# A change to a kernel

A Trainium2 kernel in raw Bass. Each change is traced through the code before it is run; then its result is given, and at the end why.

## The inputs

From the reference program:

~~~python
kernel_name = 'mk_vit_tower_cls_d1_tok_img768_r4_0b9cc5'
~~~

The reference program's inputs, by name, type and shape:

~~~text
x: float32 [16, 3, 96, 96]
cls_tok: float32 [1, 1, 192]
L0_tok_ln_gamma: float32 [3840]
L0_tok_ln_beta: float32 [3840]
L0_tok_W: float32 [192, 3840]
L0_tok_b: float32 [192]
L0_attn_wq: float32 [192, 192]
L0_attn_wk: float32 [192, 192]
L0_attn_wv: float32 [192, 192]
L0_attn_wo: float32 [192, 192]
L0_ffn_Wg: float32 [8, 192]
L0_ffn_bg: float32 [8]
L0_ffn_Wqkv: float32 [576, 192]
L0_ffn_bqkv: float32 [576]
L0_ffn_Wproj: float32 [192, 192]
L0_ffn_bproj: float32 [192]
L0_ffn_A: float32 [8, 16, 192]
L0_ffn_ba: float32 [8, 16]
L0_ffn_Bm: float32 [8, 576, 16]
L0_ffn_bb: float32 [8, 576]
~~~

## The kernel

This version passes the check below. Parts that the changes do not touch are left out, as marked.

~~~python
from contextlib import ExitStack
import concourse.bass as bass
from concourse import mybir
from concourse.alu_op_type import AluOpType as ALU
F32 = mybir.dt.float32
F32R = mybir.dt.float32r
BF16 = mybir.dt.bfloat16
U32 = mybir.dt.uint32
ACT = mybir.ActivationFunctionType
AX_X = mybir.AxisListType.X
P = 128
IMG = 16
CH = 3
GRID = 6
ROWS = 2 * GRID
WINS = GRID + 1
NPATCH = GRID * GRID
SEQ = NPATCH + 1
DIM = 192
HEADS = 12
HD = DIM // HEADS
EXP = 8
RANK = 16
TILES = IMG // 2
SLOT = 64
PDIM = 16 * 16 * 5 * CH
LN_EPS = 1e-5
LIN = DIM + EXP + 1
KB = DIM - P + EXP + 1
HCELLS = IMG // 2 * ROWS * WINS
HALF = IMG // 2 * NPATCH
PAIR = 4 * HD
SMAX_SCALE = HD ** -0.5
C_ID = 0
C_SELW = C_ID + P
C_SELB = C_SELW + P
C_STACK = C_SELB + P
C_COS = C_STACK + 64
C_SIN = C_COS + HD
C_TOK = C_SIN + HD
C_NTOK = C_TOK + 1
C_ONE = C_NTOK + 1
C_W0 = C_ONE + 1
C_W1 = C_W0 + 1
C_SELS = C_W1 + 1
C_IOTA = C_SELS + 2
C_HALF = C_IOTA + EXP
C_MEAN = C_HALF + TILES
C_MASK = C_MEAN + 1
C_N = C_MASK + 6 * SEQ
L_QKV1 = 0
L_O1 = L_QKV1 + 2 * 3 * DIM
L_QKV2 = L_O1 + 2 * DIM
L_AR = L_QKV2 + 3 * 3 * DIM
L_P2 = L_AR + 2 * (P + EXP)
L_BAR = L_P2 + 2 * DIM
L_BP = L_BAR + P + EXP
L_N = L_BP + DIM
def vit_tower(nc, x, tokw, tokgb, lnb, cls, lw, con, out):
    with ExitStack() as ctx:
        def sb(name, shape, dt=F32):
            return ctx.enter_context(nc.sbuf_tensor(name, shape, dt))
        def sem(name):
            return ctx.enter_context(nc.semaphore(name))
# ... lines 65 to 70 left out
        wg = sb("wg", [P, 2, 10, DIM])
        ws = sb("ws", [P, CH, 8, 3 * P], F32R)
        gb = sb("gb", [P, CH * 10, 2])
        brow = sb("brow", [1, DIM + P])
        clsT = sb("clsT", [P, 2])
        cn = sb("cn", [P, C_N])
        mk = sb("mk", [P, P + 6 * SEQ], BF16)
        lws = sb("lws", [P, L_N])
        eT = sb("eT", [P, 2, TILES, P])
        rows = sb("rows", [P, DIM])
        wmean = sb("wmean", [P, DIM])
        stT = sb("stT", [P, TILES, P])
        bmrep = sb("bmrep", [P, DIM])
# ... lines 84 to 92 left out
        hal = sb("hal", [P, P + EXP])
        rt = sb("rt", [P, 8, EXP])
        rti = sb("rti", [P, EXP], U32)
        hw = sb("hw", [P, P])
        rc = win[:, 0, 0:2].rearrange("p a (g d) -> p (a g) d", d=HD)
        rs = win[:, 0, 2:4].rearrange("p a (g d) -> p (a g) d", d=HD)
        qr = sb("qr", [P, 2, 24, 32])
        vs = sb("vs", [P, 2, HEADS, 32])
        qT = sb("qT", [P, 2, 3, P])
        kT = sb("kT", [P, 2, 3, P])
        pr = sb("pr", [P, 6, 2, SLOT])
        mx = sb("mx", [P, HEADS])
        pT = sb("pT", [P, 6, 2, SLOT])
        rec = sb("rec", [P, 2, HEADS])
        oT = sb("oT", [P, 2, P])
        pso = ctx.enter_context(nc.psum_tensor("pso", [P, 2, 512], F32))
        ppt = ctx.enter_context(nc.psum_tensor("ppt", [P, 2, 512], F32))
        bank = [pso[:, 0, :], pso[:, 1, :], ppt[:, 0, :], ppt[:, 1, :]]
        bank += [ctx.enter_context(nc.psum_tensor(f"bank{i}", [P, 512], F32)) for i in range(4, 8)]
        ident = cn[:, C_ID:C_ID + P]
        identb = mk[:, 0:P]
        maskb = mk[:, P:P + 6 * SEQ]
        d_x = [[sem(f"d_x{c}_first"), sem(f"d_x{c}_rest")] for c in range(CH)]
        d_w = [[sem(f"d_w{c}_outer"), sem(f"d_w{c}_centre")] for c in range(CH)]
        d_gb, d_cn, d_misc, d_lw, d_out = sem("d_gb"), sem("d_cn"), sem("d_misc"), sem("d_lw"), sem("d_out")
        v_fill = sem("v_fill")
        v_wg = sem("v_wg")
        v_xl = sem("v_xl")
# ... lines 121 to 127 left out
        v_mv = sem("v_mv")
        v_xn = sem("v_xn")
        v_rope = sem("v_rope")
        g_qr = sem("g_qr")
        g_bias = sem("g_bias")
        a_kt = sem("a_kt")
        a_qr = sem("a_qr")
        v_p = sem("v_p")
# ... lines 136 to 144 left out
        a_xt = sem("a_xt")
        a_v = sem("a_v")
# ... lines 147 to 152 left out
        g_fill = sem("g_fill")
# ... lines 154 to 169 left out
        p_o = sem("p_o")
        p_pr = sem("p_pr")
        p_ar = sem("p_ar")
        p_hw = sem("p_hw")
        block = ctx.enter_context(nc.Block())
        UNITS = 2 * TILES
        def cells_of(h):
            return slice(h * HCELLS, (h + 1) * HCELLS)
        def x_bank(u):
            return bank[7 if u < TILES else 4]
        @block.sync
        def _(sp):
            sp.dma_start(gb[:], tokgb).then_inc(d_gb, 16)
            for c in range(CH):
# ... lines 184 to 188 left out
                if c == 1:
                    sp.dma_start(cn[:], con).then_inc(d_cn, 16)
            sp.dma_start(brow[:], lnb).then_inc(d_misc, 16)
            sp.dma_start(clsT[:], cls).then_inc(d_misc, 16)
# ... lines 193 to 196 left out
            sp.wait_ge(d_out, 16 * TILES)
        @block.gpsimd
        def _(pool):
            nc.gpsimd.memset(qr[:], 0.0).then_inc(g_fill, 1)
            nc.gpsimd.memset(pr[:], 0.0).then_inc(g_fill, 1)
            nc.gpsimd.memset(pT[:], 0.0).then_inc(g_fill, 1)
            nc.gpsimd.memset(vs[:], 0.0).then_inc(g_fill, 1)
            nc.gpsimd.memset(xn[:], 1.0).then_inc(g_fill, 1)
            pool.wait_ge(d_cn, 16)
            nc.gpsimd.tensor_copy(mk[:, 0:P], cn[:, C_ID:C_ID + P])
            nc.gpsimd.tensor_copy(mk[:, P:P + 6 * SEQ], cn[:, C_MASK:C_N]).then_inc(g_fill, 1)
            for c in range(2):
                for h in range(2):
                    pool.wait_ge(d_x[c][h], 16)
            nc.gpsimd.tensor_tensor(xsum[:], xin[:, 0], xin[:, 1], ALU.add).then_inc(g_sum, 1)
            pool.wait_ge(a_sq, 2)
            nc.gpsimd.tensor_tensor(xsq[:, 1], xsq[:, 0], xsq[:, 1], ALU.add).then_inc(g_sum, 1)
            for h in range(2):
                pool.wait_ge(d_x[2][h], 16)
            pool.wait_ge(g_sum, 1)
            nc.gpsimd.tensor_tensor(xsum[:], xsum[:], xin[:, 2], ALU.add).then_inc(g_sum, 1)
            pool.wait_ge(a_sq, 3)
            pool.wait_ge(g_sum, 2)
            nc.gpsimd.tensor_tensor(xsq[:, 1], xsq[:, 1], xsq[:, 0], ALU.add).then_inc(g_sum, 1)
            pool.wait_ge(v_var, 1)
            nc.gpsimd.tensor_tensor(st[:, 3, :], st[:, 2, :], cn[:, C_HALF:C_HALF + TILES], ALU.pow).then_inc(g_rstd0, 1)
            def root(u):
                pool.wait_ge(v_mv, u + 1)
                if u >= 2:
                    pool.wait_ge(v_xn, u - 1)
                nc.gpsimd.tensor_tensor(mv[:, u % 2, 3:4], mv[:, u % 2, 2:3], cn[:, C_HALF:C_HALF + 1],
                                        ALU.pow).then_inc(g_rstd, 1)
            def rotate(u):
                h = HD // 2
                pool.wait_ge(v_rope, u + 1)
                if u >= 2:
                    pool.wait_ge(p_kt, u - 1)
                nc.gpsimd.tensor_tensor(qr[:, u % 2, :, 0:h], rc[:, :, 0:h], rs[:, :, h:HD], ALU.subtract)
                nc.gpsimd.tensor_tensor(qr[:, u % 2, :, h:HD], rc[:, :, h:HD], rs[:, :, 0:h], ALU.add).then_inc(g_qr, 1)
            def add_bias(u):
                pool.wait_ge(v_xn, u + 1)
                pool.wait_ge(d_lw, 16)
                nc.gpsimd.tensor_tensor(hid[:, u % TILES, :], hid[:, u % TILES, :], lws[:, L_BP:L_BP + DIM],
                                        ALU.add).then_inc(g_bias, 1)
            root(0)
            for u in range(UNITS):
# ... lines 243 to 249 left out
        def _(act):
            for h in range(2):
                act.dma_start(xin[:, 0, cells_of(h)], x[:, 0, cells_of(h)]).then_inc(d_x[0][h], 16)
            def x_high(c):
                for h in range(2):
                    cells = cells_of(h)
                    act.wait_ge(d_x[c][h], 16)
                    nc.scalar.activation(xh[:, c, cells], xin[:, c, cells], ACT.Copy).then_inc(a_xh, 1)
            def w_high(c, part):
                k = slice(4 * part, 4 * part + 4)
                act.wait_ge(v_wg, 2 * c + part + 1)
                nc.scalar.activation(ws[:, c, k, 0:P], wg[:, c % 2, k, 0:P], ACT.Copy)
                nc.scalar.activation(ws[:, c, k, 2 * P:2 * P + 64], wg[:, c % 2, k, P:DIM], ACT.Copy).then_inc(a_wh, 1)
            def square(c):
                if c == 2:
                    act.wait_ge(g_sum, 2)
                nc.scalar.activation(xsq[:, c % 2], xin[:, c], ACT.Square).then_inc(a_sq, 1)
# ... lines 267 to 277 left out
            for i in range(2):
                nc.scalar.activation(
                    stT[:, 4 * i:4 * i + 4, :].rearrange("p t (s q) -> p t s q", s=2)[:, :, :, 0:NPATCH],
                    bank[5 + i][:, 0:HALF].rearrange("p (t s q) -> p t s q", t=4, s=2), ACT.Copy).then_inc(a_stT, 1)
            def embed_evac(i):
                act.wait_ge(p_emb, i + 1)
                nc.scalar.activation(
                    eT[:, 0, 4 * i:4 * i + 4, :].rearrange("p t (s q) -> p t s q", s=2)[:, :, :, 0:NPATCH],
                    bank[2 * i][:, 0:HALF].rearrange("p (t s q) -> p t s q", t=4, s=2), ACT.Copy).then_inc(a_eT, 1)
            def xt_evac(u):
                act.wait_ge(p_xt, u + 1)
                if u >= 1:
                    act.wait_ge(p_v, u)
                b = x_bank(u)
                nc.scalar.activation(xT[0:64, 1, :], b[0:64, P:2 * P], ACT.Copy)
                nc.scalar.activation(xT[:, 0, :], b[:, 0:P], ACT.Copy).then_inc(a_xt, 1)
            def router_exp(u):
                act.wait_ge(v_lg, u - TILES + 1)
                nc.scalar.activation(rt[:, 2, :], rt[:, 1, :], ACT.Exp, accum_out=rt[:, 3, 0:1]).then_inc(a_re, 1)
            def hw_evac(u):
                act.wait_ge(p_hw, u - TILES + 1)
                nc.scalar.activation(xwT[0:KB, :], bank[5][0:KB, P:2 * P], ACT.Copy)
                nc.scalar.activation(hwT[:], bank[5][:, 0:P], ACT.Copy).then_inc(a_hw, 1)
            def qr_evac(u):
                act.wait_ge(p_qk, u + 1)
                act.wait_ge(p_kt, u - 1)
                nc.scalar.activation(qr[:, u % 2, :, 0:HD], bank[6][:, 0:2 * DIM].rearrange("p (g d) -> p g d", d=HD),
                                     ACT.Copy).then_inc(a_qr, 1)
            def v_evac(u):
                act.wait_ge(g_fill, 4)
                act.wait_ge(p_v, u + 1)
                if u >= 2:
                    act.wait_ge(p_o, u - 1)
                v = vs[:, u % 2].rearrange("p (n s) d -> p n (s d)", s=2)
                for s in range(2):
                    at = s * (32 + HD)
                    e = nc.scalar.activation(v[:, :, at:at + HD], bank[7][:, 0:DIM].rearrange(
                        "p (n s d) -> p n s d", s=2, d=HD)[:, :, s, :], ACT.Copy)
                e.then_inc(a_v, 1)
            def qkt_evac(u):
                act.wait_ge(p_qt, u + 1)
                if u >= 2:
                    act.wait_ge(p_s, u - 1)
                nc.scalar.activation(qT[:, u % 2].rearrange("p b t -> p (b t)"), bank[5][:, 0:3 * P],
                                     ACT.Copy).then_inc(a_qt, 1)
                act.wait_ge(p_kt, u + 1)
                nc.scalar.activation(kT[:, u % 2].rearrange("p b t -> p (b t)"), bank[6][:, 0:3 * P],
                                     ACT.Copy).then_inc(a_kt, 1)
            def exps(u):
                act.wait_ge(v_p, u + 1)
                nc.scalar.activation(pr[:, :, :, 0:SEQ], pr[:, :, :, 0:SEQ], ACT.Exp, scale=SMAX_SCALE).then_inc(a_e, 1)
            def pt_evac(u):
                act.wait_ge(g_fill, 3)
                act.wait_ge(p_pt, u + 1)
                if u >= 1:
                    act.wait_ge(p_o, u)
                nc.scalar.activation(pT[:].rearrange("p (y b) s q -> p y (b s) q", y=2)[:, :, :, 0:SEQ],
                                     ppt[:, :, 0:3 * P].rearrange("p y (g q) -> p y g q", q=SLOT)[:, :, :, 0:SEQ],
                                     ACT.Copy).then_inc(a_pt, 1)
            def o_evac(u):
                act.wait_ge(p_o, u + 1)
                if u >= 1:
                    act.wait_ge(p_pr, u)
                for k, n in ((0, P), (1, 64)):
                    e = nc.scalar.activation(oT[0:n, k, :].rearrange("p (i q) -> p i q", i=2),
                                             ppt[0:n, :, SLOT * k:SLOT * k + SLOT], ACT.Copy)
                e.then_inc(a_ot, 1)
            embed_evac(0)
# ... lines 346 to 368 left out
        def _(dve):
            made = [0]
            def mark(ins):
                ins.then_inc(v_self, 1)
                made[0] += 1
                return made[0]
            def after(n):
                dve.wait_ge(v_self, n)
# ... lines 377 to 397 left out
            def w_low(c, part):
                k = slice(4 * part, 4 * part + 4)
                dve.wait_ge(a_wh, 2 * c + part + 1)
                nc.vector.tensor_tensor(ws[:, c, k, P:2 * P], wg[:, c % 2, k, 0:P], ws[:, c, k, 0:P].bitcast(F32),
                                        ALU.subtract)
                nc.vector.tensor_tensor(ws[:, c, k, 2 * P + 64:3 * P], wg[:, c % 2, k, P:DIM],
                                        ws[:, c, k, 2 * P:2 * P + 64].bitcast(F32), ALU.subtract).then_inc(v_wl, 1)
            def x_low(c):
                dve.wait_ge(a_xh, 2 * c + 2)
                nc.vector.tensor_tensor(xl[:, c], xin[:, c], xh[:, c].bitcast(F32), ALU.subtract).then_inc(v_xl, 1)
            w_scale(0, 0)
            nc.vector.memset(eT[:, 0], 0.0).then_inc(v_fill, 1)
# ... lines 410 to 435 left out
            after(m)
            nc.vector.tensor_scalar(st[:, 2, :], st[:, 5, :], 0.0, LN_EPS, ALU.max, ALU.add).then_inc(v_var, 1)
            def embed_low(i):
                dve.wait_ge(p_emb, i + 1)
                nc.vector.tensor_copy(cl[:, 1, 4 * i:4 * i + 4, :, 0:NPATCH],
                                      bank[2 * i + 1][:, 0:HALF].rearrange("p (t s q) -> p t s q", t=4, s=2)).then_inc(v_eT, 1)
# ... lines 442 to 447 left out
            def token(u):
                dve.wait_ge(p_ht, u + 1)
                m = mark(nc.vector.scalar_tensor_tensor(hid[:, u, :], bank[5][:, 0:DIM], st[:, 6, u:u + 1],
                                                        bmrep[:], ALU.mult, ALU.add))
                after(m)
            def stats(u):
                if u >= TILES:
                    dve.wait_ge(v_h, u - TILES + 1)
                m = mark(nc.vector.bn_stats(bns[:, u % 2, :], hid[:, u % TILES, :]))
                after(m)
                m = mark(nc.vector.bn_aggr(mv[:, u % 2, 0:2], bns[:, u % 2, :]))
                after(m)
                nc.vector.tensor_scalar(mv[:, u % 2, 2:3], mv[:, u % 2, 1:2], LN_EPS, None, ALU.add).then_inc(v_mv, 1)
            def normalise(u):
                if u == 0:
                    dve.wait_ge(g_fill, 5)
                dve.wait_ge(g_rstd, u + 1)
                if u >= 2:
                    dve.wait_ge(p_xt, u - 1)
                if u >= TILES + 2:
                    dve.wait_ge(p_hw, u - TILES - 1)
                nc.vector.tensor_scalar(xn[:, u % 2, 0:DIM], hid[:, u % TILES, :], mv[:, u % 2, 0:1],
                                        mv[:, u % 2, 3:4], ALU.subtract, ALU.mult).then_inc(v_xn, 1)
            def rope(u):
                if u == 0:
                    dve.wait_ge(g_fill, 1)
                else:
                    dve.wait_ge(g_qr, u)
                dve.wait_ge(p_qk, u + 1)
                src = bank[6][:, 0:2 * DIM].rearrange("p (g d) -> p g d", d=HD)
                cos = cn[:, C_COS:C_COS + HD].unsqueeze(1).to_broadcast([P, 24, HD])
                sin = cn[:, C_SIN:C_SIN + HD].unsqueeze(1).to_broadcast([P, 24, HD])
                nc.vector.tensor_tensor(rc, src, cos, ALU.mult)
                nc.vector.tensor_tensor(rs, src, sin, ALU.mult).then_inc(v_rope, 1)
            def softmax_shift(u):
                dve.wait_ge(g_fill, 2)
                dve.wait_ge(p_s, u + 1)
                if u >= 1:
                    dve.wait_ge(p_pt, u)
                s = pso[:, :, 0:6 * SEQ].rearrange("p y (g k) -> p y g k", k=SEQ)
                m = mark(nc.vector.tensor_reduce(mx[:].rearrange("p (y g) -> p y g", y=2), s, AX_X, ALU.max))
                after(m)
                nc.vector.tensor_tensor(
                    pr[:].rearrange("p (y b) i k -> p y (b i) k", y=2)[:, :, :, 0:SEQ], s,
                    mx[:].rearrange("p (y g) -> p y g", y=2).unsqueeze(3).to_broadcast([P, 2, 6, SEQ]),
                    ALU.subtract).then_inc(v_p, 1)
            def divide(u):
                dve.wait_ge(a_e, u + 1)
                e = pr[:, :, :, 0:SEQ].rearrange("p g i k -> p (g i) k")
                m = mark(nc.vector.tensor_reduce(rec[:, 0, :], e, AX_X, ALU.add))
                after(m)
                m = mark(nc.vector.reciprocal(rec[:, 1, :], rec[:, 0, :]))
                after(m)
                nc.vector.tensor_tensor(e, e, rec[:, 1, :].unsqueeze(2).to_broadcast([P, HEADS, SEQ]),
                                        ALU.mult).then_inc(v_pn, 1)
            def residual(u):
                t = u % TILES
                dve.wait_ge(p_pr, u + 1)
                if u >= TILES:
                    dve.wait_ge(g_bias, u - TILES + 1)
                nc.vector.tensor_tensor(hid[:, t, :], hid[:, t, :], bank[4][:, 0:DIM],
                                        ALU.add).then_inc(v_h, 1)
            def router(u):
                n = u - TILES
# ... lines 512 to 519 left out
                after(m)
                nc.vector.tensor_scalar(rt[:, 1, :], lg, rt[:, 0, 0:1], None, ALU.subtract).then_inc(v_lg, 1)
                m = mark(nc.vector.max_index(rti[:], rt[:, 0, :], lg))
                after(m)
# ... lines 524 to 565 left out
        def _(pe):
            xhv = xh[:].rearrange("p c (i r m) -> p c i r m", r=ROWS, m=WINS)
            xlv = xl[:].rearrange("p c (i r m) -> p c i r m", r=ROWS, m=WINS)
            def cells(a):
                i0, i1 = (1, GRID) if a == 0 else (0, GRID - 1) if a == 3 else (0, GRID)
                r0 = 2 * i0 - 1 + a
                return i0, i1, slice(r0, r0 + 2 * (i1 - i0) - 1, 2)
            def moving(v, a, half, ih):
                return v[:, 8 * ih:8 * ih + 8, cells(a)[2], half:half + GRID]
            def patches(b, a):
                i0, i1, _ = cells(a)
                return b[:, 0:HALF].rearrange("p (n i j) -> p n i j", i=GRID, j=GRID)[:, :, i0:i1, :]
            pe.wait_ge(v_fill, 1)
            pe.wait_ge(d_gb, 16)
            def row_sums(c):
                pe.wait_ge(d_w[c][0], 16)
                pe.wait_ge(d_w[c][1], 16)
                for k in range(10):
                    n = 10 * c + k
                    g = n % 4
                    mm = pe.matmul(bank[4][32 * g:32 * g + 2, 0:DIM], gb[:, n, :], win[:, c, k, :],
                                   start=(n < 4), stop=(n >= CH * 10 - 4), tile_position=(0, 32 * g))
                return mm
            HIGH = ((0, xhv, 0),)
            X_LOW = ((0, xlv, 0),)
            W_LOW = ((2, xhv, 1), (2, xlv, 1), (1, xhv, 0))
            def windows(c, k, ih, passes):
                kind, a2, half = k // 4, (k // 2) % 2, k % 2
                a = 1 + a2 if kind == 1 else 3 * a2
                for part, v, b0 in passes:
                    opens = c == 0 and k == 0 and v is xhv and part != 1
                    closes = c == CH - 1 and k == 7 and (part == 1 or (part == 2 and v is xlv))
                    mm = pe.matmul(patches(bank[2 * ih + b0], a), ws[:, c, k, part * P:(part + 1) * P],
                                   moving(v[:, c], a, half, ih), start=opens, stop=closes, skip_group_check=True)
                return mm
            def wait_high(c, part):
                pe.wait_ge(a_xh, 2 * c + 2)
                pe.wait_ge(a_wh, 2 * c + part + 1)
            def wait_low(c, part):
                pe.wait_ge(v_xl, c + 1)
                pe.wait_ge(v_wl, 2 * c + part + 1)
# ... lines 607 to 620 left out
            for c in range(2):
# ... lines 622 to 629 left out
                mm = row_sums(c + 1)
            mm.then_inc(p_rows, 1)
            pe.wait_ge(v_fill, 2)
            pe.wait_ge(g_sum, 4)
            planes = [v.rearrange("p (i r m) -> p i r m", r=ROWS, m=WINS) for v in (xsum[:], xsq[:, 1])]
            for n, a in enumerate((1, 0, 3, 2)):
                for ih in range(2):
                    for g in range(4):
                        half = g % 2
                        w = C_ONE if a in (0, 3) else C_W0 + half
                        mm = pe.matmul(patches(bank[5 + ih][32 * g:32 * g + 1, :], a), cn[:, w:w + 1],
                                       moving(planes[g // 2], a, half, ih), start=(n == 0), stop=(n == 3),
                                       tile_position=(0, 32 * g))
            mm.then_inc(p_st, 1)
            def last_channel(ks, ih):
                for k in ks:
                    wait_high(2, k // 4)
                    wait_low(2, k // 4)
                    mm = windows(2, k, ih, HIGH + X_LOW + W_LOW)
                return mm
# ... lines 650 to 655 left out
            pe.matmul(bank[4][:, DIM:2 * DIM], brow[:, DIM:DIM + P], brow[:, 0:DIM],
                      start=False, stop=True).then_inc(p_rep, 1)
            last_channel(range(2, 3), 0)
            pe.wait_ge(a_stT, 2)
            for t in range(TILES):
                mm = pe.matmul(bank[6][:, 2 * t:2 * t + 2], stT[:, t, :], cn[:, C_SELS:C_SELS + 2], start=True, stop=True)
            mm.then_inc(p_sp, 1)
            last_channel(range(3, 8), 0).then_inc(p_emb, 1)
            def embed_token(u):
                pe.wait_ge(a_eT, 1 + u // 4)
                pe.wait_ge(v_eT, 1 + u // 4)
                if u >= 2:
                    pe.wait_ge(a_qt, u - 1)
                pe.transpose(bank[5][:, 0:P], eT[:, 0, u, :], ident)
                pe.matmul(bank[5][:, P:DIM], eT[:, 1, u, :], cn[:, C_STACK:C_STACK + 64], start=False, stop=False,
                          skip_group_check=True)
                pe.matmul(bank[5][:, 0:DIM], stT[:, u, :], wmean[:], start=False, stop=True,
                          skip_group_check=True).then_inc(p_ht, 1)
            def x_transpose(u):
                pe.wait_ge(v_xn, u + 1)
                if u >= TILES:
                    pe.wait_ge(v_h, u - 2)
                elif u >= 1:
                    pe.wait_ge(a_v, u)
                b = x_bank(u)
                pe.transpose(b[:, 0:P], xn[:, u % 2, 0:P], ident)
                pe.transpose(b[0:64, P:2 * P], xn[:, u % 2, P:DIM], ident).then_inc(p_xt, 1)
            def qk_rotary(u):
                w = lws[:, L_QKV1:L_O1].rearrange("p (k n) -> p k n", k=2)
                pe.wait_ge(a_xt, u + 1)
                if u >= 1:
                    pe.wait_ge(a_kt, u)
                else:
                    pe.wait_ge(v_var, 1)
                pe.matmul(bank[6][:, 0:2 * DIM], xT[:, 0, :], w[:, 0, 0:2 * DIM], start=True, stop=False)
                pe.matmul(bank[6][:, 0:2 * DIM], xT[0:64, 1, :], w[0:64, 1, 0:2 * DIM],
                          start=False, stop=True).then_inc(p_qk, 1)
            def values(u):
                w = lws[:, L_QKV1:L_O1].rearrange("p (k n) -> p k n", k=2)
                if u >= 1:
                    pe.wait_ge(a_v, u)
                pe.matmul(bank[7][:, 0:DIM], xT[:, 0, :], w[:, 0, 2 * DIM:3 * DIM], start=True, stop=False)
                pe.matmul(bank[7][:, 0:DIM], xT[0:64, 1, :], w[0:64, 1, 2 * DIM:3 * DIM],
                          start=False, stop=True).then_inc(p_v, 1)
            def low_rank(u):
                pe.wait_ge(a_xt, u + 1)
                w = lws[:, L_AR:L_P2].rearrange("p (k n) -> p k n", k=2)
                pe.matmul(bank[4][:, 0:P + EXP], xT[:, 0, :], w[:, 0], start=True, stop=False)
                pe.matmul(bank[4][:, 0:P + EXP], xT[0:64, 1, :], w[0:64, 1], start=False, stop=True).then_inc(p_ar, 1)
            def qk_direct(u):
                pe.wait_ge(a_kt, u)
                pe.matmul(bank[6][:, 0:2 * DIM], xT[:, 0, :], lws[:, L_QKV2:L_QKV2 + 2 * DIM], start=True, stop=False)
            def v_direct(u):
                pe.wait_ge(a_v, u)
                pe.matmul(bank[7][:, 0:DIM], xT[:, 0, :], lws[:, L_QKV2 + 2 * DIM:L_QKV2 + 3 * DIM],
                          start=True, stop=False)
            def qk_biased(u):
                pe.wait_ge(a_hw, u - TILES + 1)
                pe.matmul(bank[6][:, 0:2 * DIM], xwT[0:KB, :], lws[0:KB, L_QKV2 + 3 * DIM:L_QKV2 + 5 * DIM],
                          start=False, stop=False)
            def qkv_experts(u):
                w = lws[:, L_QKV2:L_AR].rearrange("p (k n) -> p k n", k=3)
                pe.matmul(bank[6][:, 0:2 * DIM], hwT[:], w[:, 2, 0:2 * DIM], start=False, stop=True).then_inc(p_qk, 1)
                pe.matmul(bank[7][:, 0:DIM], xwT[0:KB, :], w[0:KB, 1, 2 * DIM:3 * DIM], start=False, stop=False)
                pe.matmul(bank[7][:, 0:DIM], hwT[:], w[:, 2, 2 * DIM:3 * DIM], start=False, stop=True).then_inc(p_v, 1)
            def hw_transpose(u):
                pe.wait_ge(v_hw, u - TILES + 1)
                pe.wait_ge(a_qt, u)
                pe.transpose(bank[5][:, 0:P], hw[:], ident)
                pe.transpose(bank[5][0:KB, P:2 * P], xn[:, u % 2, P:LIN], ident).then_inc(p_hw, 1)
            def qk_transpose(u):
                if u < TILES:
                    pe.wait_ge(g_qr, u + 1)
                else:
                    pe.wait_ge(a_qr, u - TILES + 1)
                q = qr[:, u % 2].rearrange("p (k b g) d -> p k b (g d)", k=2, b=3)
                if u + 1 < TILES:
                    pe.wait_ge(v_xn, u + 2)
                for b in range(3):
                    mm = pe.transpose(bank[5][:, b * P:(b + 1) * P], q[:, 0, b, :], ident)
                mm.then_inc(p_qt, 1)
                for b in range(3):
                    mm = pe.transpose(bank[6][:, b * P:(b + 1) * P], q[:, 1, b, :], ident)
                mm.then_inc(p_kt, 1)
            def scores(u):
                pe.wait_ge(a_qt, u + 1)
                pe.wait_ge(a_kt, u + 1)
                if u >= 1:
                    pe.wait_ge(v_p, u)
                else:
                    pe.wait_ge(a_eT, 1)
                    pe.wait_ge(v_eT, 1)
                masked = u < TILES
                if masked:
                    pe.wait_ge(g_fill, 6)
                    for y in range(2):
                        pe.matmul(bank[y][:, 0:6 * SEQ], identb, maskb, start=True, stop=True,
                                  skip_group_check=True)
                for b in range(3):
                    for i in range(2):
                        for r in range(4):
                            y, s = r // 2, r % 2
                            col = (2 * b + i) * SEQ
                            mm = pe.matmul(bank[y][SLOT * s:SLOT * s + SLOT, col:col + SEQ],
                                           qT[32 * r:32 * r + 32, u % 2, b, SLOT * i:SLOT * i + SLOT],
                                           kT[32 * r:32 * r + 32, u % 2, b, SLOT * i:SLOT * i + SEQ],
                                           start=not masked, stop=True,
                                           tile_position=(32 * r, SLOT * s), skip_group_check=True)
                mm.then_inc(p_s, 1)
            def p_transpose(u):
                pe.wait_ge(v_pn, u + 1)
                if u >= 1:
                    pe.wait_ge(a_ot, u)
                else:
                    pe.wait_ge(a_eT, 2)
                    pe.wait_ge(v_eT, 2)
                for g in range(6):
                    mm = pe.transpose(bank[2 + g // 3][:, (g % 3) * P:(g % 3) * P + P],
                                      pr[:, g].rearrange("p i k -> p (i k)"), ident)
                mm.then_inc(p_pt, 1)
            def attend(u):
                pe.wait_ge(a_pt, u + 1)
                pe.wait_ge(a_v, u + 1)
                for g in range(6):
                    y, b = g // 3, g % 3
                    c, k = g % 4, g // 4
                    for s in range(2):
                        for i in range(2):
                            mm = pe.matmul(bank[2 + i][32 * c:32 * c + 32, SLOT * k:SLOT * k + SLOT],
                                           vs[SLOT * i:SLOT * i + SLOT, u % 2, 4 * b + 2 * y + s, :],
                                           pT[SLOT * i:SLOT * i + SLOT, g, s, :],
                                           start=(s == 0), stop=(s == 1), tile_position=(SLOT * i, 32 * c))
                mm.then_inc(p_o, 1)
            def project(u):
                pe.wait_ge(a_ot, u + 1)
                if u >= 1:
                    pe.wait_ge(v_h, u)
                if TILES <= u + 2 < UNITS:
                    pe.wait_ge(v_lg, u + 3 - TILES)
                at = L_O1 if u < TILES else L_P2
                for k, n in ((0, P), (1, 64)):
                    mm = pe.matmul(bank[4][:, 0:DIM], oT[0:n, k, :], lws[0:n, at + k * DIM:at + (k + 1) * DIM],
                                   start=(k == 0), stop=(k == 1))
                mm.then_inc(p_pr, 1)
            last_channel(range(0, 1), 1)
            embed_token(0)
# ... lines 802 to 806 left out
            for u in range(UNITS + 2):
# ... lines 808 to 824 left out
                    embed_token(u + 1)
                if layer1:
                    qk_rotary(u)
                if layer2:
                    qk_direct(u)
                    hw_transpose(u)
                    v_direct(u)
                if b >= 0:
                    attend(b)
                if layer1:
                    values(u)
                if u == 0:
                    last_channel(range(5, 6), 1)
                if layer2:
                    qk_biased(u)
                if b >= 0:
                    project(b)
                if layer2:
                    qkv_experts(u)
def shape_constants():
    import numpy as np
    c = np.zeros((P, C_N), np.float32)
    tok = np.arange(P) % SLOT
    real = (tok < NPATCH).astype(np.float32)
    c[:, C_ID:C_ID + P] = np.eye(P)
# ... lines 850 to 854 left out
    c[:, C_STACK:C_STACK + 64] = np.tile(np.eye(64), (2, 1))
    pos = np.where(tok < NPATCH, tok + 1, 0).astype(np.float32)
    freq = np.float32(10000.0) ** (-np.arange(0, HD, 2, dtype=np.float32) / HD)
    ang = (pos[:, None] * freq[None, :]).astype(np.float32)
    c[:, C_COS:C_COS + HD] = np.tile(np.cos(ang), (1, 2))
    c[:, C_SIN:C_SIN + HD] = np.tile(np.sin(ang), (1, 2))
    c[:, C_TOK], c[:, C_NTOK], c[:, C_ONE] = real, 1 - real, 1
    right = np.arange(P) >= 64
    c[:, C_W0], c[:, C_W1] = 1 + right, 2 - right
    c[:, C_IOTA:C_IOTA + EXP] = np.arange(EXP)
    c[:, C_HALF:C_HALF + TILES] = -0.5
    place = np.r_[np.arange(1, SEQ), 0]
    hidden = np.where(place[None, :] > place[:, None], np.float32(-1e30), np.float32(0))
    for s in range(2):
        c[SLOT * s:SLOT * s + SEQ, C_MASK:C_N] = np.tile(hidden, (1, 6))
    return c
def kernel(**inputs):
    import numpy as np
    import concourse.bacc as bacc
    from concourse.bass_utils import run_bass_kernel_spmd
    a = {k: np.asarray(v) for k, v in inputs.items()}
    x = a["x"].reshape(IMG, CH, ROWS, 8, GRID, 2, 8)
    xp = np.zeros((2, 8, 8, CH, IMG, ROWS, WINS), np.float32)
    xp[1, :, :, :, :, :, 0:GRID] = x[:, :, :, :, :, 0].transpose(3, 5, 1, 0, 2, 4)
    xp[0, :, :, :, :, :, 1:WINS] = x[:, :, :, :, :, 1].transpose(3, 5, 1, 0, 2, 4)
    xp = xp.reshape(P, CH, IMG * ROWS * WINS)
    def tok_tiles(w):
        w = w.reshape(-1, 2, 8, 16, 5, CH)
        t = np.zeros((2, 8, 8, CH, 10, w.shape[0]), np.float32)
        copy = {(0, 0): 1, (1, 1): 2, (0, 1): 3, (1, 0): 4}
        for k in range(8):
            kind, a2, half = k // 4, (k // 2) % 2, k % 2
            row = 1 + a2 if kind == 1 else 3 * a2
            s = w[:, row % 2, :, :, copy[(row // 2, half)], :].reshape(-1, 8, 2, 8, CH)
            t[:, :, :, :, k] = s.transpose(2, 1, 3, 4, 0)
        for a2 in range(2):
            s = w[:, a2, :, :, 0, :].reshape(-1, 8, 2, 8, CH).transpose(2, 1, 3, 4, 0)
            t[1, :, :, :, 8 + a2], t[0, :, :, :, 8 + a2] = s[0], s[1]
        return t.reshape(P, CH, 10, -1)
    tokw = tok_tiles(a["L0_tok_W"])
    tokgb = tok_tiles(np.stack([a["L0_tok_ln_gamma"], a["L0_tok_ln_beta"]])).reshape(P, CH * 10, 2)
    cls = np.zeros((P, 2), np.float32)
    cls[:, 0] = a["cls_tok"].reshape(DIM)[:P]
    cls[:DIM - P, 1] = a["cls_tok"].reshape(DIM)[P:]
    lnb = np.zeros((1, DIM + P), np.float32)
    lnb[0, :DIM] = a["L0_tok_b"]
    lnb[0, DIM:] = np.arange(P) % SLOT < NPATCH
    lw = np.zeros((P, L_N), np.float32)
    def put(at, w):
        n = w.shape[1]
        lw[:, at:at + n] = w[:P]
        lw[:w.shape[0] - P, at + n:at + 2 * n] = w[P:]
    halves = np.r_[np.arange(0, HD, 2), np.arange(1, HD, 2)]
    wq, wk = (a[f"L0_attn_{n}"].reshape(HEADS, HD, DIM)[:, halves].reshape(DIM, DIM) for n in ("wq", "wk"))
    put(L_QKV1, np.concatenate([wq, wk, a["L0_attn_wv"]]).T)
    wqkv = np.concatenate([a["L0_ffn_Wqkv"].T, a["L0_ffn_bb"], a["L0_ffn_bqkv"][None]])
    put(L_QKV2, wqkv)
    lw[:, L_QKV2 + 6 * DIM:L_AR] = a["L0_ffn_Bm"].transpose(0, 2, 1).reshape(EXP * RANK, 3 * DIM)
    put(L_AR, np.concatenate([a["L0_ffn_A"].reshape(EXP * RANK, DIM), a["L0_ffn_Wg"]]).T)
    for at, w in ((L_O1, a["L0_attn_wo"]), (L_P2, a["L0_ffn_Wproj"])):
        put(at, w.T.reshape(3, 2, 2, HD, DIM).transpose(1, 0, 2, 3, 4).reshape(DIM, DIM))
    lw[:, L_BAR:L_BAR + P] = a["L0_ffn_ba"].reshape(1, -1)
    lw[:, L_BAR + P:L_BP] = a["L0_ffn_bg"][None]
    lw[:, L_BP:L_N] = a["L0_ffn_bproj"][None]
    arrays = {"in_x": xp, "in_tokw": tokw, "in_tokgb": tokgb, "in_b": lnb, "in_cls": cls,
              "in_lw": lw, "in_con": shape_constants()}
    arrays = {k: np.ascontiguousarray(v) for k, v in arrays.items()}
    nc = bacc.Bacc("TRN2", target_bir_lowering=False, num_devices=1)
    args = [nc.dram_tensor(k, v.shape, mybir.dt.from_np(v.dtype), kind="ExternalInput").ap() for k, v in arrays.items()]
    out = nc.dram_tensor("out", (TILES, P, DIM), F32, kind="ExternalOutput").ap()
    vit_tower(nc, *args, out)
    got = run_bass_kernel_spmd(nc, [arrays], core_ids=[0]).results[0]["out"]
    got = got.reshape(IMG, SLOT, DIM)
    return np.concatenate([got[:, NPATCH:SEQ], got[:, 0:NPATCH]], axis=1)
~~~

## The check

Each version is built for the chip and then run in the instruction-level simulator with its race detector on. The run must end, and the outputs must be finite and agree with the reference within bounds. A version can fail by a data race, a semaphore race, a deadlock, NaN or inf, wrong values, a read of memory that it has not written, or a refusal by the build. The simulator fills memory that was never written with NaN and refuses most reads of bytes that still belong to an earlier tile.

## Change 1, to the kernel above

~~~diff
--- before.py
+++ after.py
@@ -96,10 +96,10 @@
         hw = sb("hw", [P, P])
         rc = win[:, 0, 0:2].rearrange("p a (g d) -> p (a g) d", d=HD)
         rs = win[:, 0, 2:4].rearrange("p a (g d) -> p (a g) d", d=HD)
-        qr = sb("qr", [P, 2, 24, 32])
+        qr = sb("qr", [P, 2, 3 * DIM + 2 * HD])
         vs = sb("vs", [P, 2, HEADS, 32])
-        qT = sb("qT", [P, 2, 3, P])
-        kT = sb("kT", [P, 2, 3, P])
+        qT = sb("qT", [96, 2, 2, P])
+        kT = sb("kT", [96, 2, 4, P])
         pr = sb("pr", [P, 6, 2, SLOT])
         mx = sb("mx", [P, HEADS])
         pT = sb("pT", [P, 6, 2, SLOT])
@@ -173,6 +173,13 @@
         p_hw = sem("p_hw")
         block = ctx.enter_context(nc.Block())
         UNITS = 2 * TILES
+        def q_slots(u):
+            return qr[:, u % 2, 0:DIM].rearrange("p (h d) -> p h d", d=HD)
+        def k_slots(u):
+            k = qr[:, u % 2, DIM:DIM + 2 * (DIM + HD)].rearrange("p (e c) -> p e c", e=2)
+            return k[:, :, 0:DIM].rearrange("p e (n c) -> p e n c", c=32)[:, :, :, 0:HD]
+        def by_parity(k):
+            return k.rearrange("p (n e) d -> p e n d", e=2)
         def cells_of(h):
             return slice(h * HCELLS, (h + 1) * HCELLS)
         def x_bank(u):
@@ -231,8 +238,12 @@
                 pool.wait_ge(v_rope, u + 1)
                 if u >= 2:
                     pool.wait_ge(p_kt, u - 1)
-                nc.gpsimd.tensor_tensor(qr[:, u % 2, :, 0:h], rc[:, :, 0:h], rs[:, :, h:HD], ALU.subtract)
-                nc.gpsimd.tensor_tensor(qr[:, u % 2, :, h:HD], rc[:, :, h:HD], rs[:, :, 0:h], ALU.add).then_inc(g_qr, 1)
+                for lo, hi, op in ((0, h, ALU.subtract), (h, HD, ALU.add)):
+                    c, s = rc[:, :, lo:hi], rs[:, :, h - lo:2 * h - lo]
+                    nc.gpsimd.tensor_tensor(q_slots(u)[:, :, lo:hi], c[:, 0:HEADS], s[:, 0:HEADS], op)
+                    last = nc.gpsimd.tensor_tensor(k_slots(u)[:, :, :, lo:hi], by_parity(c[:, HEADS:2 * HEADS]),
+                                                   by_parity(s[:, HEADS:2 * HEADS]), op)
+                last.then_inc(g_qr, 1)
             def add_bias(u):
                 pool.wait_ge(v_xn, u + 1)
                 pool.wait_ge(d_lw, 16)
@@ -301,27 +312,27 @@
             def qr_evac(u):
                 act.wait_ge(p_qk, u + 1)
                 act.wait_ge(p_kt, u - 1)
-                nc.scalar.activation(qr[:, u % 2, :, 0:HD], bank[6][:, 0:2 * DIM].rearrange("p (g d) -> p g d", d=HD),
+                nc.scalar.activation(q_slots(u), bank[6][:, 0:DIM].rearrange("p (h d) -> p h d", d=HD), ACT.Copy)
+                nc.scalar.activation(k_slots(u), by_parity(bank[6][:, DIM:2 * DIM].rearrange("p (h d) -> p h d", d=HD)),
                                      ACT.Copy).then_inc(a_qr, 1)
             def v_evac(u):
                 act.wait_ge(g_fill, 4)
                 act.wait_ge(p_v, u + 1)
                 if u >= 2:
                     act.wait_ge(p_o, u - 1)
-                v = vs[:, u % 2].rearrange("p (n s) d -> p n (s d)", s=2)
                 for s in range(2):
-                    at = s * (32 + HD)
-                    e = nc.scalar.activation(v[:, :, at:at + HD], bank[7][:, 0:DIM].rearrange(
-                        "p (n s d) -> p n s d", s=2, d=HD)[:, :, s, :], ACT.Copy)
+                    h = slice(6 * s, 6 * s + 6)
+                    e = nc.scalar.activation(vs[:, u % 2, h, s * HD:s * HD + HD],
+                                             bank[7][:, 0:DIM].rearrange("p (h d) -> p h d", d=HD)[:, h], ACT.Copy)
                 e.then_inc(a_v, 1)
             def qkt_evac(u):
                 act.wait_ge(p_qt, u + 1)
                 if u >= 2:
                     act.wait_ge(p_s, u - 1)
-                nc.scalar.activation(qT[:, u % 2].rearrange("p b t -> p (b t)"), bank[5][:, 0:3 * P],
+                nc.scalar.activation(qT[:, u % 2].rearrange("p b t -> p (b t)"), bank[5][0:96, 0:2 * P],
                                      ACT.Copy).then_inc(a_qt, 1)
                 act.wait_ge(p_kt, u + 1)
-                nc.scalar.activation(kT[:, u % 2].rearrange("p b t -> p (b t)"), bank[6][:, 0:3 * P],
+                nc.scalar.activation(kT[:, u % 2].rearrange("p b t -> p (b t)"), bank[6][0:96, 0:4 * P],
                                      ACT.Copy).then_inc(a_kt, 1)
             def exps(u):
                 act.wait_ge(v_p, u + 1)
@@ -488,7 +499,7 @@
                 m = mark(nc.vector.tensor_reduce(mx[:].rearrange("p (y g) -> p y g", y=2), s, AX_X, ALU.max))
                 after(m)
                 nc.vector.tensor_tensor(
-                    pr[:].rearrange("p (y b) i k -> p y (b i) k", y=2)[:, :, :, 0:SEQ], s,
+                    pr[:].rearrange("p g i k -> p i g k")[:, :, :, 0:SEQ], s,
                     mx[:].rearrange("p (y g) -> p y g", y=2).unsqueeze(3).to_broadcast([P, 2, 6, SEQ]),
                     ALU.subtract).then_inc(v_p, 1)
             def divide(u):
@@ -728,14 +739,12 @@
                     pe.wait_ge(g_qr, u + 1)
                 else:
                     pe.wait_ge(a_qr, u - TILES + 1)
-                q = qr[:, u % 2].rearrange("p (k b g) d -> p k b (g d)", k=2, b=3)
-                if u + 1 < TILES:
-                    pe.wait_ge(v_xn, u + 2)
-                for b in range(3):
-                    mm = pe.transpose(bank[5][:, b * P:(b + 1) * P], q[:, 0, b, :], ident)
+                for b in range(2):
+                    mm = pe.transpose(bank[5][0:96, b * P:(b + 1) * P], qr[:, u % 2, 96 * b:96 * b + 96], ident)
                 mm.then_inc(p_qt, 1)
-                for b in range(3):
-                    mm = pe.transpose(bank[6][:, b * P:(b + 1) * P], q[:, 1, b, :], ident)
+                for b in range(4):
+                    at = DIM + 96 * b
+                    mm = pe.transpose(bank[6][0:96, b * P:(b + 1) * P], qr[:, u % 2, at:at + 96], ident)
                 mm.then_inc(p_kt, 1)
             def scores(u):
                 pe.wait_ge(a_qt, u + 1)
@@ -751,16 +760,13 @@
                     for y in range(2):
                         pe.matmul(bank[y][:, 0:6 * SEQ], identb, maskb, start=True, stop=True,
                                   skip_group_check=True)
-                for b in range(3):
-                    for i in range(2):
-                        for r in range(4):
-                            y, s = r // 2, r % 2
-                            col = (2 * b + i) * SEQ
-                            mm = pe.matmul(bank[y][SLOT * s:SLOT * s + SLOT, col:col + SEQ],
-                                           qT[32 * r:32 * r + 32, u % 2, b, SLOT * i:SLOT * i + SLOT],
-                                           kT[32 * r:32 * r + 32, u % 2, b, SLOT * i:SLOT * i + SEQ],
-                                           start=not masked, stop=True,
-                                           tile_position=(32 * r, SLOT * s), skip_group_check=True)
+                for n in range(12):
+                    r, i, s = n % 3, n // 2 % 2, n % 2
+                    mm = pe.matmul(bank[i][SLOT * s:SLOT * s + SLOT, 2 * r * SEQ:2 * (r + 1) * SEQ],
+                                   qT[32 * r:32 * r + 32, u % 2, s, SLOT * i:SLOT * i + SLOT],
+                                   kT[32 * r:32 * r + 32, u % 2, s:4:2, SLOT * i:SLOT * i + SEQ],
+                                   start=not masked, stop=True,
+                                   tile_position=(32 * r, SLOT * s), skip_group_check=True)
                 mm.then_inc(p_s, 1)
             def p_transpose(u):
                 pe.wait_ge(v_pn, u + 1)
@@ -777,12 +783,11 @@
                 pe.wait_ge(a_pt, u + 1)
                 pe.wait_ge(a_v, u + 1)
                 for g in range(6):
-                    y, b = g // 3, g % 3
                     c, k = g % 4, g // 4
                     for s in range(2):
                         for i in range(2):
                             mm = pe.matmul(bank[2 + i][32 * c:32 * c + 32, SLOT * k:SLOT * k + SLOT],
-                                           vs[SLOT * i:SLOT * i + SLOT, u % 2, 4 * b + 2 * y + s, :],
+                                           vs[SLOT * i:SLOT * i + SLOT, u % 2, 6 * s + g, :],
                                            pT[SLOT * i:SLOT * i + SLOT, g, s, :],
                                            start=(s == 0), stop=(s == 1), tile_position=(SLOT * i, 32 * c))
                 mm.then_inc(p_o, 1)
@@ -912,7 +917,7 @@
     lw[:, L_QKV2 + 6 * DIM:L_AR] = a["L0_ffn_Bm"].transpose(0, 2, 1).reshape(EXP * RANK, 3 * DIM)
     put(L_AR, np.concatenate([a["L0_ffn_A"].reshape(EXP * RANK, DIM), a["L0_ffn_Wg"]]).T)
     for at, w in ((L_O1, a["L0_attn_wo"]), (L_P2, a["L0_ffn_Wproj"])):
-        put(at, w.T.reshape(3, 2, 2, HD, DIM).transpose(1, 0, 2, 3, 4).reshape(DIM, DIM))
+        put(at, w.T.reshape(2, 6, HD, DIM).transpose(1, 0, 2, 3).reshape(DIM, DIM))
     lw[:, L_BAR:L_BAR + P] = a["L0_ffn_ba"].reshape(1, -1)
     lw[:, L_BAR + P:L_BP] = a["L0_ffn_bg"][None]
     lw[:, L_BP:L_N] = a["L0_ffn_bproj"][None]
~~~

### Trace

1. The diff, hunk by hunk.
 - Buffers: `qr` becomes [128, 2, 608], `qT` [96, 2, 2, 128], `kT` [96, 2, 4, 128].
 - New views: `q_slots`, `k_slots`, `by_parity`.
 - `rotate`: four Pool instructions in place of two, into `qr`.
 - `qr_evac`: two ACT copies out of bank 6. `v_evac`: new head slots in `vs`.
 - `qkt_evac`: 96 partitions, 256 columns of bank 5 and 512 of bank 6.
 - `softmax_shift`: other output order in `pr`.
 - `qk_transpose`: two plus four transposes; the wait on `v_xn` goes.
 - `scores`: 12 matmuls with 74 columns each, banks 0 and 1.
 - `attend`: `vs` index `6 * s + g`. Host: other row order of wo and Wproj.

2. Extent of `qr`. 3*192+32 = 608. Queries take 0:192, 16 per head. The k range is 192:608, two blocks of 208, of which 0:192 is split into six slots of 32 with the first 16 used. Even head 2n lies at 192+32n, odd head 2n+1 at 400+32n. The last odd head ends at 400+160+16 = 576, inside the row. The three buffers together change by -1280, -1024 and +1024 bytes per partition, so space shrinks.

3. Are padding columns read unwritten? The transposes read 0:192 and 192:576. Pads such as 208:224 and 384:400 are never written by `rotate` or `qr_evac`. `memset(qr[:], 0.0).then_inc(g_fill, 1)` covers them; `rope(0)` waits `g_fill` 1 and `rotate(0)` waits `v_rope`, which puts the fill before every writer and reader.

4. `rotate` operands. For lo=0: c = rc[..., 0:8], s = rs[..., 8:16], subtract. For lo=8: s = rs[..., 0:8], add. This is the old pair of formulas. k views are [128, 2, 6, 8] on both sides after `by_parity`, three free dimensions, all SBUF, which Pool may read. The four outputs are disjoint, and each core works on its own partitions in order. `last.then_inc` sits on the final one, once per u, so the counts of `g_qr` hold.

5. Transposes. Queries: b=0 puts heads 0 to 5 on rows 16h, b=1 heads 6 to 11. Keys: b=0 starts at 192 with heads 0, 2, 4 on rows 0, 32, 64; b=1 at 288 with 6, 8, 10; b=2 at 384 with head 1 at 400, row 16, then rows 48 and 80; b=3 at 480 with heads 7, 9, 11 likewise. Outputs are [96, 128], and 4*128 = 512 fp32 fill bank 6 exactly, within one bank. The evacuation shapes are [96, 256] and [96, 512], equal on both sides.

6. `scores`. n=0 gives (r,i,s)=(0,0,0); n=5 gives (2,0,1); n=11 gives (2,1,1). The pair (i,s) follows n mod 4 and r follows n mod 3, so all 12 combinations occur once. For s=1, `s:4:2` selects blocks 1 and 3: heads 6+2r and 7+2r. The q rows 32r hold the same two heads, and the zero pads in k remove the wrong one. The first 37 columns are the even head, the next 37 the odd one, so column group g on partition half s is head 6s+g. Columns reach 6*37 = 222, as the mask matmul covers.

7. Is the operand legal? The moving operand is [32, 2, 37], the output [64, 74]; element counts agree, and partition starts 0, 32, 64 match `tile_position`. Other matmuls here keep equal dimensionality, so whether the builder insists on it is not shown. The hardware takes step/count pairs, so nothing in the machine refuses it.

8. Do row tiles collide? Formerly row r always wrote bank r//2, half r%2. Now bank 0, half 0 is written by r=0 (n=0), r=1 (n=4), r=2 (n=8). The Trainium skill's PSUM page says two TensorE writes from different row tiles into one bank × quadrant can raise the collision on silicon, so this is a real hardware risk. It also says matmuls start and complete in program order. For a simulator ordering one engine's queue, these writes touch disjoint columns in queue order. With `start=True` unmasked, a later start clears only bits of columns already finished; in the masked case nothing starts after the mask. Values hold.

9. Softmax and p. s is [128, 2 (i), 6 (g), 37]; `pr` rearranged to "p i g k" has the same shape, and the maximum is indexed the same way. `divide` normalises every (g, i) by itself. `p_transpose` of `pr[:, g]` gives partitions 64i+k and columns 64s+q, which `pt_evac` stores under g and s.

10. Values and output. `v_evac` writes heads 6s to 6s+5 at lane offset 16s; the other lanes stay zero from the fill, in both halves of `vs`. `attend` adds s=0 and s=1 in lanes 32c, so the oT row for g is 32g+16s+d. The host order reshape(2, 6, HD, DIM) then (1, 0, 2, 3) gives g, s, d: head 6s+g. For g=4, row 128 falls in k=1, which agrees.

11. The removed wait `pe.wait_ge(v_xn, u + 2)`. `embed_token(u+1)` fills bank 5 columns 0:192 and `token(u+1)` reads them on DVE; `qk_transpose(u)` then writes columns 0:256. What still orders this for u=0? `embed_token(1)` precedes `qk_rotary(0)` in the queue. If PE issues `x_transpose(1)` before `qk_transpose(0)`, its `pe.wait_ge(v_xn, u + 1)` with u=1 is the same value 2, and the removed wait was redundant. Alternatively, DVE running `token(1)` before `rope(0)` covers it through `v_rope` and `g_qr`, because `token` ends with `after(m)`.

12. Which order holds? The start of the PE loop body and the DVE loop are left out. The printed `embed_token(u+1)` waits `a_qt` u for u>=1, so `qk_transpose(u-1)` lies earlier in iteration u or before. `x_transpose(u)` waits `a_v` u, so it lies after `values(u-1)`, also in the hidden start of iteration u. Either order there fits. PE issues `embed_token(u+1)` before `qk_rotary(u)`, so `p_ht` comes before `p_qk`, and a DVE stream following that order reads the token first. A middle trip u=4 behaves alike; for u=7 the old wait did not exist. The point stays open on printed lines.

13. Other bank reuse. `qk_transpose` overwrites bank 6 after `rope` or `qr_evac` has read it, closed by `g_qr` or `a_qr`. The next `qk_rotary` waits `a_kt`, incremented after the 512-column copy. In layer 2, `qk_biased` waits `a_hw` before the later transposes use bank 5.

14. Weighing. Head mapping, fills, extents and counts agree throughout. The riskiest access is the write of bank 5 in `qk_transpose` without `v_xn`; two independent plausible orders close it, and a bank 5 data race is the result if neither holds. Next come the row tiles of step 8 and the shape of step 7. The forecast is a pass, with a data race as the main alternative.

Verdict before the run: it passes the check (chance of passing: 69 in 100).

### Result

The version failed with a data race.

~~~text
PsumBankConflict: PSUM bank conflict (core 0): PE WRITE(pso) and the earlier PE WRITE(pso) both use PSUM bank 0, partitions 0-31, and nothing orders them: the earlier instruction is PE instruction #336 and engine PE is only synchronized with PE instructions through #328. PSUM collision: two Tensor Engine matmuls from different row tiles (stationary operands at SBUF partitions 0 and 32, tiling mode 32x64) write the same PSUM bank quadrant (partitions 0-63 and 0-63) without ordering. The PE array runs different row tiles of one tiling mode concurrently; on trn2 this is NRT error 1004 (PSUM_COLLISION) at 4 or more fp32 columns per matmul and silently wrong sums at 1-2 columns.
Prior Instruction I-1848 :  PE Matmult out=[dt.float32@pso_set:[[1024, 64], [1, 74]]] in=[dt.float32@kT_set:[[1024, 32], [256, 2], [1, 37]], dt.float32@qT_set:[[512, 32], [1, 64]]] start_tensor_calc=False stop_tensor_calc=True tile_size=(32, 64) tile_position=(0, 0) 
Current Instruction I-1852 :  PE Matmult out=[dt.float32@pso_set+74:[[1024, 64], [1, 74]]] in=[dt.float32@kT_set+32768:[[1024, 32], [256, 2], [1, 37]], dt.float32@qT_set+16384:[[512, 32], [1, 64]]] start_tensor_calc=False stop_tensor_calc=True tile_size=(32, 64) tile_position=(32, 0) 
~~~

## Trying a fix

Step 8 found it: the row tiles at partitions 0 and 32 are `n=0` and `n=4`, both in bank 0, half 0, columns 0 and 74. The checker wants completion ordering, so each four matmuls must wait for the previous four.

~~~diff
--- before.py
+++ after.py
@@ -172,4 +172,5 @@
         p_ar = sem("p_ar")
         p_hw = sem("p_hw")
+        p_turn = sem("p_turn")
         block = ctx.enter_context(nc.Block())
         UNITS = 2 * TILES
@@ -763,4 +764,6 @@
                 for n in range(12):
                     r, i, s = n % 3, n // 2 % 2, n % 2
+                    if n in (4, 8):
+                        pe.wait_ge(p_turn, 2 * u + n // 4)
                     mm = pe.matmul(bank[i][SLOT * s:SLOT * s + SLOT, 2 * r * SEQ:2 * (r + 1) * SEQ],
                                    qT[32 * r:32 * r + 32, u % 2, s, SLOT * i:SLOT * i + SLOT],
@@ -768,4 +771,6 @@
                                    start=not masked, stop=True,
                                    tile_position=(32 * r, SLOT * s), skip_group_check=True)
+                    if n in (3, 7):
+                        mm.then_inc(p_turn, 1)
                 mm.then_inc(p_s, 1)
             def p_transpose(u):
~~~

Within four consecutive `n`, every pair of bank and half occurs once. The waits before `n=4` and `n=8` therefore separate all row tiles that share a quadrant. `p_turn` rises by two per unit, matching `2 * u + n // 4`, and every increment precedes its wait on PE, so no deadlock arises. The removed `v_xn` wait on later trips and the unseen rest of the run remain the risks; the first unit's transposes evidently passed. Chance of passing: 85 in 100.

The patched version passed the check.

The pass confirms that completion waits between the three groups of four matmuls cure the fault; the patched version was not run on a chip. The new layout stays. `n=4` also waits for `n=1` to `n=3`, which share no bank half with it, so the waits order more than the rule asks. An increment on each matmul, with a wait only for `n - 4`, would order less; that form was not run.

## Why change 1 failed

The Trainium skill's PSUM page leaves it to software to synchronise different row tiles of one tiling mode that write one bank × quadrant; disjoint columns do not help. Before the change, `y, s = r // 2, r % 2` gave each row tile its own bank and half, so no wait was needed. A chip would be at risk: the page gives the error as measured at 4 or more fp32 columns per matmul, and these write 74. This kernel itself was not run on one.

The trace in hindsight. Step 8 went wrong. It listed the colliding writes and recalled the rule, then closed the matter with "For a simulator ordering one engine's queue, these writes touch disjoint columns in queue order". That assumed the checker does not model this collision. It also took in-order start and completion as separation, although the Trainium skill's TensorE page describes row tiles running concurrently, with starts about 4 ns apart.

Step 14 then ranked the bank 5 write in `qk_transpose` above this fault. The patched version passes without the removed `v_xn` wait, so the check bears that suspicion out nowhere; which left-out lines order the write is not shown. Step 7's doubt is answered too: the message prints the matmul built with the two-dimensional moving pattern. The head mapping, extents and byte changes of steps 2 to 6 recount correctly.

To carry over. When a change remaps row-tiled matmuls, list for each PSUM bank and quadrant which stationary start partitions write it. Two different row tiles of one tiling mode there, with no wait for completion between them, can collide, whatever the columns and despite in-order issue on TensorE.
